# A change to a kernel

A Trainium2 kernel in raw Bass. Each change is traced through the code before it is run; then its result is given, and at the end why.

## The inputs

From the reference program:

~~~python
kernel_name = 'mk_vit_tower_postln_d1_tok_img256_r4_4946d8'
~~~

The reference program's inputs, by name, type and shape:

~~~text
x: float32 [32, 64, 64, 1]
L0_tok_p_w: float32 [3, 32]
L0_tok_p_b: float32 [32]
L0_tok_fw1: float32 [4, 32, 32, 12, 12, 2]
L0_tok_fw2: float32 [4, 32, 32, 12, 12, 2]
L0_tok_w_w: float32 [4, 32, 32]
L0_tok_w_b: float32 [4, 32]
L0_tok_bn_g: float32 [4, 32]
L0_tok_bn_b: float32 [4, 32]
L0_tok_q_w: float32 [32, 1]
L0_tok_q_b: float32 [1]
L0_attn_Wq: float32 [4, 64, 64]
L0_attn_Wk: float32 [4, 64, 64]
L0_attn_Wv: float32 [4, 64, 64]
L0_attn_Wo: float32 [4, 64, 64]
L0_attn_bo: float32 [4, 64]
L0_attn_ln1_g: float32 [4, 64]
L0_attn_ln1_b: float32 [4, 64]
L0_attn_W1: float32 [4, 64, 256]
L0_attn_b1: float32 [4, 256]
L0_attn_W2: float32 [4, 256, 64]
L0_attn_b2: float32 [4, 64]
L0_attn_ln2_g: float32 [4, 64]
L0_attn_ln2_b: float32 [4, 64]
L0_ffn_sW1: float32 [64, 64]
L0_ffn_sb1: float32 [64]
L0_ffn_sW2: float32 [64, 128]
L0_ffn_sb2: float32 [128]
L0_ffn_sW3: float32 [128, 64]
L0_ffn_sb3: float32 [64]
L0_ffn_eW1: float32 [4, 64, 128]
L0_ffn_eb1: float32 [4, 128]
L0_ffn_eW2: float32 [4, 128, 64]
L0_ffn_eb2: float32 [4, 64]
L0_ffn_eW3: float32 [4, 64, 64]
L0_ffn_eb3: float32 [4, 64]
L0_ffn_gW: float32 [64, 4]
L0_ffn_gb: float32 [4]
~~~

## The kernel

This version passes the check below. Parts that the changes do not touch are left out, as marked.

~~~python
import itertools
import numpy as np
import concourse.bass as bass
from concourse import mybir
from contextlib import ExitStack
LAYERS = 4
BATCH = 32
S = 64
CH = 32
MODES = 12
Q = 32
P = 128
PAIRS = BATCH // 2
EPS = 1e-5
T_FWD_Y, T_FRONT_Y, T_FWD_X, T_INV_X, T_INV_Y, T_AVERAGE, T_FIRST, T_PICK, T_SIGN, T_ALL = \
    0, 64, 128, 640, 896, 1024, 1152, 1280, 1312, 1313
W_LIFT, W_CONV, W_PARAMS, W_TURNED = 0, 128, 256, 270
GRID_X, GRID_Y, GRID_ALL = 0, 128, 256
L_X, L_Y, L_PIXELS, L_SPECTRA, L_WEIGHTS, L_TURNED, L_ALL = 0, 128, 256, 512, 560, 608, 736
C_CROSS, C_ENERGY, C_PAIRS, C_SELF, C_SQUARES, C_MEAN, C_ALL = 0, 6, 12, 13, 14, 46, 48
def x_of(layout, quadrant, chunk):
    a, c = chunk // 4, chunk % 4
    return 16 * a + 4 * quadrant + c if layout == 0 else 16 * quadrant + 4 * a + c
def constants():
    two_pi = 2.0 * np.pi / S
    y = np.arange(S)
    ky = np.arange(MODES)
# ... lines 28 to 32 left out
    fwd_y = np.tile(both_y.reshape(2, Q, Q).transpose(1, 0, 2).reshape(Q, 2 * Q), (4, 1))
# ... lines 34 to 38 left out
    for layout in range(2):
# ... lines 40 to 49 left out
    inv_x = np.zeros((2, 2, 2, 2, 16, 2, S))
    for layout in range(2):
# ... lines 52 to 60 left out
        for par in range(2):
            inv_y[t, par, 0:6, 0, t % 2] = (weight * cy).T[par::2]
            inv_y[t, par, 0:6, 1, t % 2] = -(weight * sy).T[par::2]
    average = np.tile(np.eye(CH), (4, 4)) / 4.0
# ... lines 65 to 69 left out
    sign = np.tile(np.repeat([1.0, -1.0], CH), 2)[:, None]
# ... lines 71 to 90 left out
        both = np.einsum("jk,m->jkm", wave_x @ fx, wave_y @ fy)
# ... lines 92 to 106 left out
    for ky in range(MODES):
        pair, par = ky // 2, ky % 2
# ... lines 109 to 135 left out
def tower_layout(x, p_w, p_b, fw1, fw2, w_w, w_b, bn_g, bn_b, q_w, q_b):
# ... lines 137 to 144 left out
    conv = np.tile(w_w.transpose(1, 0, 2).reshape(CH, LAYERS * CH), (4, 1))
# ... lines 146 to 150 left out
    turned_back[0:CH] = np.tile(w_w[LAYERS - 1].T, (1, 4))
    weights = np.concatenate([lift.reshape(P, P), conv, np.tile(params, (4, 1)), turned_back], axis=1)
    lift_rows = np.tile(np.concatenate([p_w.T, p_b[:, None]], axis=1), (4, 1))
    return [np.ascontiguousarray(a) for a in (pixels, turned, weights, lift_rows, modes)]
def tower_kernel(nc, pixels, turned, weights, lift_rows, modes, table, grid, grid_spectra, tower_out):
    f32 = mybir.dt.float32
    ALU = mybir.AluOpType
    ACT = mybir.ActivationFunctionType
    L = LAYERS
    RING = 4
    KW = MODES * 2 * CH
    KYP = MODES // 2
    OCT = 4
    QUADS = 8
    UNITS = 4 * OCT
    FU = PAIRS // 2
    BLK = 16 * 2 * S
    with ExitStack() as ctx:
        def sb(name, shape):
            return ctx.enter_context(nc.sbuf_tensor(name, shape, f32))
        def sem(name):
            return ctx.enter_context(nc.semaphore(name))
        V = sb("V", [P, 16 * BATCH * S])
        MZ = sb("MZ", [P, MODES * 512])
        A = sb("A", [P, 8192])
        r_ky = sb("r_ky", [P, RING * MODES * 2 * CH])
        tab = sb("tab", [P, T_ALL])
        wts = sb("wts", [P, W_TURNED])
        lift_w = sb("lift_w", [P, 4 * CH])
# ... lines 180 to 185 left out
        ps = ctx.enter_context(nc.psum_tensor("ps", [P, 4096], f32))
        fwd_y = tab[:, T_FWD_Y:T_FWD_Y + 2 * Q]
        front_y = tab[:, T_FRONT_Y:T_FRONT_Y + 2 * Q]
        fwd_x = [[tab[:, T_FWD_X + P * (2 * a + r):T_FWD_X + P * (2 * a + r + 1)] for r in range(2)] for a in range(2)]
        inv_x = [tab[:, T_INV_X + P * a:T_INV_X + P * (a + 1)] for a in range(2)]
        inv_y = tab[:, T_INV_Y:T_INV_Y + P]
        sign = tab[:, T_SIGN:T_SIGN + 1]
# ... lines 193 to 195 left out
        conv_w = [wts[:, W_CONV + CH * l:W_CONV + CH * (l + 1)] for l in range(L)]
        w_bias, bn_gain, bn_bias = ([wts[:, W_PARAMS + L * k + l:W_PARAMS + L * k + l + 1] for l in range(L)] for k in range(3))
        q_gain, q_bias = (wts[:, W_PARAMS + 3 * L + i:W_PARAMS + 3 * L + i + 1] for i in range(2))
        Vk = V[:, :].rearrange("p (k n) -> p k n", k=16)
        Vm = V[:, :].rearrange("p (m r n) -> p m r n", m=4, r=4)
        T = [A[:, BLK * i:BLK * (i + 1)] for i in range(3)]
        Y = A[:, 6144:8192]
        G = [A[:, 2048 * i:2048 * (i + 1)] for i in range(4)]
        T3 = A[:, 0:6144].rearrange("p (s k b h c) -> p b h s k c", s=3, k=16, b=2, h=2)
        W = [(r_ky[:, KW * k:KW * (k + 1)] if k < RING else A[:, KW * (k - RING):KW * (k - RING + 1)])
             .rearrange("p (k n) -> p k n", n=2 * CH) for k in range(MODES)]
        l_turned, room = A[:, 6144:7168], A[:, 7168:8192]
        l_spec, l_fixed, l_grid = room[:, 0:192], room[:, 192:576], room[:, 576:576 + 3 * MODES]
        l_waves, l_yt = MZ[:, 4096:4096 + 3 * MODES * CH], MZ[:, 5632:6144]
        grid_x, grid_y = grid_t[:, GRID_X:GRID_X + P], grid_t[:, GRID_Y:GRID_Y + P]
        last_t = r_ky[:, 0:L_ALL]
        tally = stats[:, :, :].rearrange("p n s -> p (n s)")[:, 0:C_ALL]
        weighed = stats[:, :, :].rearrange("p n s -> p (n s)")[:, C_ALL:2 * C_ALL]
        spent = [A[:, 6144:6912], A[:, 6912:7680]]
        z_one, g_one, u_out = A[:, 0:768], A[:, 1024:2048], A[:, 2048:3072]
        def bank(i, n=1):
            return ps[:, 512 * i:512 * (i + n)]
        early = 2 * PAIRS - 3 * FU - KYP
        def squares_in(u):
            return range(early + 3 * u, early + 3 * u + 3)
        late = 2 * PAIRS - KYP
        def half_of_x(quad):
            return 4 * (quad % 2) if quad < 2 else 4 * (1 - quad % 2)
        def half_of_u(q, r):
            return 4 * (r % 2) if q == OCT - 1 else 4 * (r // 2)
        s_const = sem("s_const")
        s_feat = [sem(f"s_feat{q}") for q in range(OCT)]
        s_grid = sem("s_grid")
        s_zero = sem("s_zero")
        s_lift = sem("s_lift")
        s_lyt = sem("s_lyt")
        s_lspec = sem("s_lspec")
        s_min = sem("s_min")
        s_relu = sem("s_relu")
        s_T = sem("s_T")
        s_fy = sem("s_fy")
        s_Y = sem("s_Y")
        s_fx = sem("s_fx")
# ... lines 239 to 241 left out
        s_mix = sem("s_mix")
        s_Z = sem("s_Z")
        s_X = sem("s_X")
        s_G = sem("s_G")
        s_half = sem("s_half")
        s_U = sem("s_U")
# ... lines 248 to 274 left out
        def at_least(eng, s, n):
            if n > 0:
                eng.wait_ge(s, n)
        block = ctx.enter_context(nc.Block())
        @block.sync
        def _(sp):
            sp.dma_start(l_turned, turned).then_inc(s_const, 16)
            sp.dma_start(tab[:, :], table).then_inc(s_const, 16)
            sp.dma_start(wts[:, :], weights[:, 0:W_TURNED]).then_inc(s_const, 16)
            sp.dma_start(l_grid, grid_spectra).then_inc(s_const, 16)
            sp.dma_start(lift_col[:, :], lift_rows).then_inc(s_const, 16)
            def load_modes(l, ky):
                sp.dma_start(W[ky].rearrange("p k n -> p (k n)"), modes[l * MODES + ky]).then_inc(s_rload[ky], 16)
            def load_pixels(q):
                sp.dma_start(Vk[0:P:Q, :, 512 * q:512 * (q + 1)],
                             pixels.rearrange("p (k n) -> p k n", k=16)[:, :, 512 * q:512 * (q + 1)]).then_inc(s_feat[q], 16)
            for ky in range(MODES):
                load_modes(0, ky)
            sp.dma_start(grid_t[:, :], grid[:, 0:GRID_ALL]).then_inc(s_grid, 16)
            for q in range(OCT):
                load_pixels(q)
            for l in range(1, L):
                for ky in range(RING):
                    sp.wait_ge(s_mix, KYP * (l - 1) + ky // 2 + 1)
                    load_modes(l, ky)
                sp.wait_ge(s_fy, FU * l)
                for ky in range(RING, MODES):
                    load_modes(l, ky)
            sp.wait_ge(s_mix, KYP * (L - 1) + 2)
            sp.dma_start(last_t[:, 0:L_TURNED], grid[:, GRID_ALL:]).then_inc(s_last, 16)
            sp.dma_start(last_t[:, L_TURNED:], weights[:, W_TURNED:]).then_inc(s_last, 16)
            rows = tower_out.rearrange("a (r n) -> (a r) n", r=8)
            for h, done in enumerate((s_ua, s_uv)):
                sp.wait_ge(done, 1)
                sp.dma_start(rows[:, 512 * h:512 * (h + 1)], u_out[:, 512 * h:512 * (h + 1)]).then_inc(s_out, 16)
            sp.wait_ge(s_out, 32)
        @block.gpsimd
        def _(pool):
            def negate(l, ky):
                pool.wait_ge(s_rload[ky], 16 * (l + 1))
                nc.gpsimd.tensor_scalar(W[ky][:, :, 0:CH], W[ky][:, :, 0:CH], sign, 0.0, ALU.mult, ALU.add).then_inc(s_rky, 1)
            pool.wait_ge(s_const, 80)
            for l in range(L):
                for ky in range(MODES):
                    negate(l, ky)
# ... lines 320 to 325 left out
                def relu(n):
                    pair = Vk[:, :, P * n:P * (n + 1)]
                    nc.scalar.activation(pair, pair, ACT.Relu, bias=bias, scale=scale).then_inc(s_relu, 1)
                def square(m):
                    act.wait_ge(s_conv, m + 1)
                    nc.scalar.activation(bank(6, 2), bank(6, 2), ACT.Square,
                                         accum_out=tally[:, C_SQUARES + m:C_SQUARES + m + 1]).then_inc(s_square, 1)
                def energy(k):
                    act.wait_ge(s_kept, k + 1)
                    at_least(act, s_energy, k)
                    nc.scalar.activation(spent[1], MZ[:, 1024 * k:1024 * k + 768], ACT.Square,
                                         accum_out=tally[:, C_ENERGY + k:C_ENERGY + k + 1]).then_inc(s_energy, 1)
# ... lines 338 to 377 left out
        def _(dve):
            chain = [0]
            def link(ins):
                chain[0] += 1
                ins.then_inc(s_chain, 1)
                dve.wait_ge(s_chain, chain[0])
            nc.vector.memset(ps[:, :], 0.0).then_inc(s_zero, 1)
            dve.wait_ge(s_const, 80)
            waves = l_waves.rearrange("p (f n) -> p f n", f=3)
# ... lines 387 to 393 left out
            nc.vector.transpose(l_yt.rearrange("p (k i) -> p i k", i=PAIRS),
                                bank(0).rearrange("p (i x) -> p i x", x=Q)).then_inc(s_lyt, 1)
            nc.vector.tensor_copy(lift_w[:, :], bank(2)[:, 0:P]).then_inc(s_lyt, 1)
            dve.wait_ge(s_lspec, 1)
            def lifted(k):
                two = MZ[:, 1024 * k:1024 * (k + 1)]
                link(nc.vector.transpose(two.rearrange("p (n s) -> p n s", s=Q),
                                         l_spec[:, 2 * PAIRS * k:2 * PAIRS * (k + 1)].unsqueeze(2).broadcast_to([P, 2 * PAIRS, CH])))
                for ky in range(2 * k, 2 * k + 2):
                    view = MZ[:, 512 * ky:512 * (ky + 1)].rearrange("p (i s) -> p i s", s=Q)
                    fixed = l_fixed[:, Q * ky:Q * (ky + 1)].unsqueeze(1).broadcast_to([P, PAIRS, Q])
                    nc.vector.scalar_tensor_tensor(out=view, in0=view, scalar=lift_col[:, 0:1], in1=fixed,
                                                   op0=ALU.mult, op1=ALU.add).then_inc(s_min, 1)
            for l in range(L):
                def turn(n):
                    dve.wait_ge(s_relu, PAIRS * (l - 1) + n + 1)
                    if n >= 3:
                        dve.wait_ge(s_fy, FU * (l - 1) + (n - 3) // 2 + 1)
                    nc.vector.transpose(T[n % 3].rearrange("p (k n) -> p k n", k=16), Vk[:, :, P * n:P * (n + 1)]).then_inc(s_T, 1)
                def spectra_y(u, p):
                    dve.wait_ge(s_fy, FU * (l - 1) + u + 1)
                    at_least(dve, s_fx, PAIRS * (l - 1) + 2 * u + p - 1)
                    src = bank(0, 4).rearrange("p (i s k c) -> p s c i k", i=4, s=2, k=8)[:, p]
                    nc.vector.transpose(Y[:, 1024 * p:1024 * (p + 1)].rearrange("p (c i k) -> p c i k", i=4, k=8), src).then_inc(s_Y, 1)
                def spectra_x(u):
                    dve.wait_ge(s_fx, PAIRS * (l - 1) + 2 * u + 2)
                    src = bank(4 + (2 * (u % 2) if l < L - 1 else 0), 2).rearrange("p (i n) -> p i n", i=2)[:, :, 0:MODES * CH]
                    dst = MZ[:, :].rearrange("p (k i s) -> p i k s", i=PAIRS, s=Q)[:, 2 * u:2 * u + 2]
                    nc.vector.transpose(dst, src.rearrange("p i (c k) -> p i k c", c=CH)).then_inc(s_S, 1)
                if l:
                    turn(0)
# ... lines 425 to 432 left out
                def refine():
                    link(nc.vector.reciprocal(small[:, 11:12], small[:, 10:11]))
                    link(nc.vector.tensor_tensor(small[:, 12:13], small[:, 11:12], small[:, 11:12], ALU.mult))
                    link(nc.vector.tensor_tensor(small[:, 13:14], small[:, 12:13], small[:, 9:10], ALU.mult))
                    link(nc.vector.tensor_scalar(small[:, 12:13], small[:, 13:14], -0.5, 1.5, ALU.mult, ALU.add))
                    link(nc.vector.tensor_tensor(small[:, 13:14], small[:, 12:13], small[:, 11:12], ALU.mult))
                    link(nc.vector.tensor_tensor(small[:, 0:1], small[:, 13:14], bn_gain[l], ALU.mult))
                if l == L - 1:
                    link(nc.vector.memset(tally[:, C_PAIRS:C_SELF + 1], 0.0))
                    def product(a, b, n, rows, at):
                        return nc.vector.scalar_tensor_tensor(out=spent[0][rows, 0:n], in0=a, scalar=1.0, in1=b, op0=ALU.mult, op1=ALU.mult,
                                                              accum_out=tally[rows, at:at + 1])
                    for k in range(KYP):
                        dve.wait_ge(s_mix, KYP * l + k + 1)
                        kept = MZ[:, 1024 * k:1024 * k + 768]
                        nc.vector.tensor_copy(kept.rearrange("p (h n) -> p h n", h=2),
                                              bank(2 * (k % 2), 2).rearrange("p (h n) -> p h n", h=2)[:, :, 0:384]).then_inc(s_kept, 1)
                        dve.wait_ge(s_kept, k + 1)
                        if k:
                            dve.wait_ge(s_Z, KYP * l + k + 1)
                        nc.vector.scalar_tensor_tensor(out=spent[0].rearrange("p (h n) -> p h n", h=2),
                                                       in0=bank(4, 2).rearrange("p (h n) -> p h n", h=2)[:, :, 0:384], scalar=1.0,
                                                       in1=kept.rearrange("p (h n) -> p h n", h=2), op0=ALU.mult, op1=ALU.mult,
                                                       accum_out=tally[:, C_CROSS + k:C_CROSS + k + 1]).then_inc(s_Z, 1)
                        if k == 0:
                            dve.wait_ge(s_Z, KYP * l + 1)
                            low = slice(0, 64)
                            link(product(MZ[low, 32:384], MZ[low, 416:768], 352, low, C_PAIRS))
                            link(product(MZ[low, 0:32], MZ[low, 0:32], 32, low, C_SELF))
                            nc.vector.reduce_sum(tally[:, C_MEAN:C_MEAN + 1], bank(4)[:, 0:32], mybir.AxisListType.X)
                            nc.vector.reduce_sum(tally[:, C_MEAN + 1:C_MEAN + 2], MZ[:, 0:32], mybir.AxisListType.X).then_inc(s_Z, 1)
                    dve.wait_ge(s_last, 32)
                    dve.wait_ge(s_energy, KYP)
                    dve.wait_ge(s_square, 2 * PAIRS)
                    dve.wait_ge(s_Z, KYP * l + KYP + 1)
                    link(nc.vector.tensor_tensor(weighed, tally, last_t[:, L_WEIGHTS:L_WEIGHTS + C_ALL], ALU.mult))
                    nc.vector.reduce_sum(small[:, 2:3], weighed[:, 0:C_MEAN], mybir.AxisListType.X)
# ... lines 470 to 498 left out
                    nc.vector.tensor_scalar(u_out[:, 512:1024], bank(5), small[:, 14:15], None, ALU.add).then_inc(s_uv, 1)
                    break
                if l == 0:
                    for k in range(3):
                        lifted(k)
                for k in range(KYP):
                    if l == 0 and k + 3 < KYP:
                        lifted(k + 3)
                    dve.wait_ge(s_mix, KYP * l + k + 1)
                    src = bank(2 * (k % 4), 2).rearrange("p (h j b) -> p b h j", h=2, b=BATCH)
                    dst = MZ[:, 1024 * k:1024 * (k + 1)].rearrange("p (b h j) -> p b h j", h=2, j=16)
                    nc.vector.transpose(dst, src).then_inc(s_Z, 1)
                def spread_x(quad):
                    dve.wait_ge(s_X, QUADS * l + quad + 1)
                    if quad >= 4:
                        dve.wait_ge(s_U, 2 * (UNITS * l + 4 * (quad // 2 - 1)))
                    nc.vector.transpose(G[quad % 4].rearrange("p (x o) -> p x o", o=CH),
                                        bank(half_of_x(quad), 4).rearrange("p (s x) -> p x s", x=S)).then_inc(s_G, 1)
                def moments(q, r):
                    dve.wait_ge(s_V, 2 * (UNITS * l + 4 * q + r + 1))
                    for m in range(4):
                        last = nc.vector.bn_stats(stats[:, 16 * q + 4 * r + m, :], Vm[:, m, r, 512 * q:512 * (q + 1)])
                    last.then_inc(s_stats, 1)
                spread_x(0)
                spread_x(1)
                for q in range(OCT):
                    if q + 1 < OCT:
                        spread_x(2 * q + 2)
                    moments(q, 0)
                    moments(q, 1)
                    if q + 1 < OCT:
                        spread_x(2 * q + 3)
                    moments(q, 2)
# ... lines 532 to 548 left out
        def _(pe):
# ... lines 550 to 563 left out
            for l in range(L):
                layout = l % 2
                def forward_y(u):
# ... lines 567 to 569 left out
                    for yh in range(2):
                        for j in range(4):
                            for i in range(4):
                                rows = slice(Q * i, Q * (i + 1))
                                last = nc.tensor.matmul(bank(i)[Q * j:Q * (j + 1), :].rearrange("p (s k c) -> p s k c", s=2, k=8),
                                                        fwd_y[rows, Q * yh:Q * (yh + 1)],
                                                        T3[rows, j // 2, yh, slots, 8 * (j % 2):8 * (j % 2) + 8, :],
                                                        start=yh == 0, stop=yh == 1, tile_position=(Q * i, Q * j))
                    last.then_inc(s_fy, 1)
                def forward_x(u, p):
                    pe.wait_ge(s_Y, PAIRS * (l - 1) + 2 * u + p + 1)
                    at_least(pe, s_S, FU * (l - 1) + (u - 1 if l < L - 1 else u))
                    y = Y[:, 1024 * p:1024 * (p + 1)].rearrange("p (c s) -> p c s", s=Q)
                    pair = 1 - p if u % 3 == 1 else p
                    for ri in range(2):
                        last = nc.tensor.matmul(bank(4 + (2 * (u % 2) if l < L - 1 else 0) + pair)[:, 0:MODES * CH], fwd_x[layout][ri],
                                                y[:, :, MODES * ri:MODES * (ri + 1)], start=ri == 0, stop=ri == 1)
                    last.then_inc(s_fx, 1)
                def convolve(m):
                    n = m // 2
                    pe.wait_ge(s_relu, PAIRS * (l - 1) + n + 1)
                    at_least(pe, s_square, m)
                    for j in range(4):
                        for ii in range(2):
                            rows = slice(Q * (2 * (m % 2) + ii), Q * (2 * (m % 2) + ii + 1))
                            last = nc.tensor.matmul(bank(6 + ii)[Q * j:Q * (j + 1), :].rearrange("p (k n) -> p k n", k=4), conv_w[l][rows, :],
                                                    Vk[rows, 4 * j:4 * (j + 1), P * n:P * (n + 1)], start=True, stop=True,
                                                    tile_position=(rows.start, Q * j))
                    last.then_inc(s_conv, 1)
                if l:
# ... lines 600 to 603 left out
                    forward_y(0)
                    for u in range(FU):
                        between = squares_in(u) if l == L - 1 else ()
                        forward_x(u, 0)
                        for m in between[0:1]:
                            convolve(m)
                        forward_x(u, 1)
                        for m in between[1:2]:
                            convolve(m)
                        if u + 1 < FU:
                            forward_y(u + 1)
                        for m in between[2:3]:
                            convolve(m)
                    pe.wait_ge(s_S, FU * l)
                else:
                    pe.wait_ge(s_lyt, 2)
                ring = 4 if l < L - 1 else 2
                for k in range(KYP):
                    if l == 0:
                        pe.wait_ge(s_min, 2 * k + 2)
                    pe.wait_ge(s_rky, l * MODES + 2 * k + 2)
                    if l == L - 1:
                        at_least(pe, s_kept, k - 1)
                    elif k >= 4:
                        pe.wait_ge(s_Z, KYP * l + k - 3)
                    for kx in range(MODES):
                        for par in range(2):
                            for kxh in range(2):
                                rows = slice(64 * kxh, 64 * (kxh + 1))
                                ky = 2 * k + par
                                src = MZ[rows, 512 * ky:512 * (ky + 1)].rearrange("p (i s) -> p i s", s=Q)[:, :, 2 * kx:2 * kx + 2]
                                out = bank(2 * (k % ring) + kxh)[64 * par:64 * (par + 1), BATCH * kx:BATCH * (kx + 1)]
                                last = nc.tensor.matmul(out.rearrange("p (i b) -> p i b", b=2),
                                                        W[ky][rows, kx, :], src, start=True, stop=True, tile_position=(64 * kxh, 64 * par))
                    if l == L - 1:
                        convolve(late + k)
                        if k:
                            pe.wait_ge(s_Z, KYP * l + k + 1)
                        for par in range(2):
                            for kxh in range(2):
                                for ri in range(2):
                                    rows = slice(Q * (2 * kxh + ri), Q * (2 * kxh + ri + 1))
                                    at = Q * (2 * par + ri)
                                    ky = 2 * k + par
                                    src = MZ[rows, 512 * ky:512 * (ky + 1)].rearrange("p (i k b) -> p k i b", i=PAIRS, b=2)[:, 0:MODES]
                                    last = nc.tensor.matmul(bank(4 + kxh)[at:at + Q, 0:384].rearrange("p (k i b) -> p k i b", i=PAIRS, b=2),
                                                            conv_w[l][rows, :], src, start=True, stop=True, tile_position=(rows.start, at))
                    last.then_inc(s_mix, 1)
                if l == L - 1:
                    break
                def inverse_x(quad):
                    base = half_of_x(quad)
                    if l == 0:
                        at = 512 * base + P * KYP
                        nc.tensor.matmul(ps[:, at:at + P], lift_w[0:64, :], grid_x[0:64, :], start=True, stop=True, tile_position=(0, 0))
                    for k in range(KYP):
                        for par in range(2):
                            rows = slice(64 * par, 64 * (par + 1))
                            at = 512 * (base + 2 * par) + P * k
                            last = nc.tensor.matmul(ps[:, at:at + P], MZ[rows, 1024 * k + P * quad:1024 * k + P * (quad + 1)],
                                                    inv_x[layout][rows, :], start=True, stop=True, tile_position=(64 * par, 0))
                    last.then_inc(s_X, 1)
                def unit(q, r):
                    base = half_of_u(q, r)
                    kernel, depth, back = (conv_w[l], Q, inv_y) if l else (lift_w[:, 0:CH], 1, grid_y)
                    def inverse_y(step):
                        for quad in range(2):
                            for h in range(2):
                                rows = slice(64 * h, 64 * (h + 1))
                                i = ((0, 2, 1, 3), (1, 3, 0, 2))[h][step]
                                x = Q * (16 * i + 4 * r)
                                at = 512 * (base + i) + 256 * quad + P * h
                                last = nc.tensor.matmul(ps[:, at:at + P], G[(2 * q + quad) % 4][rows, x:x + P], back[rows, :],
                                                        start=False, stop=step >= 2 and quad == 1, tile_position=(64 * h, 0))
                        return last
                    done = 2 * (UNITS * l + 4 * q + r)
                    for j in range(4):
                        for i in range(4):
                            rows = slice(Q * i, Q * i + depth)
                            nc.tensor.matmul(bank(base + i)[Q * j:Q * (j + 1), :], kernel[rows, :],
                                             Vm[rows, j, r, 512 * q:512 * (q + 1)], start=True, stop=False,
                                             tile_position=(Q * i, Q * j))
                    inverse_y(0).then_inc(s_half, 1)
                    inverse_y(1).then_inc(s_half, 1)
                    pe.wait_ge(s_half, done + 1)
                    inverse_y(2).then_inc(s_U, 1)
                    pe.wait_ge(s_half, done + 2)
                    inverse_y(3).then_inc(s_U, 1)
                pe.wait_ge(s_Z, KYP * (l + 1))
                if l == 0:
                    pe.wait_ge(s_grid, 16)
                inverse_x(0)
                inverse_x(1)
                for q in range(OCT):
                    more = q + 1 < OCT
                    if l == 0:
                        pe.wait_ge(s_feat[q], 16)
                    pe.wait_ge(s_G, QUADS * l + 2 * q + 2)
                    unit(q, 0)
                    if more:
                        at_least(pe, s_V, 2 * (UNITS * l + 4 * q))
                        inverse_x(2 * q + 2)
                    pe.wait_ge(s_V, 2 * (UNITS * l + 4 * q + (1 if more else 0)))
                    unit(q, 1)
                    if more:
                        pe.wait_ge(s_G, QUADS * l + 2 * q + 3)
                    else:
                        pe.wait_ge(s_V, 2 * (UNITS * l + 4 * q + 1))
                    unit(q, 2)
                    pe.wait_ge(s_V, 2 * (UNITS * l + 4 * q + 2))
                    if more:
                        inverse_x(2 * q + 3)
                        pe.wait_ge(s_V, 2 * (UNITS * l + 4 * q + 3))
                    unit(q, 3)
                pe.wait_ge(s_bn, 3 * l + 1)
                nc.tensor.matmul(bank(0)[:, 0:2], average, small[:, 2:4], start=True, stop=True).then_inc(s_avg, 1)
                pe.wait_ge(s_bn, 3 * l + 2)
                nc.tensor.matmul(bank(1)[:, 0:1], average, small[:, 4:5], start=True, stop=True).then_inc(s_avg, 1)
            def warm(n):
                for _ in range(n):
                    nc.tensor.matmul(bank(7), first, tab[:, 0:512], start=True, stop=True)
# ... lines 725 to 730 left out
            nc.tensor.matmul(bank(7)[:, 0:1], last_t[0:Q, L_TURNED:], small[0:Q, 15:16], start=True, stop=True,
                             tile_position=(0, 0)).then_inc(s_wp, 1)
            pe.wait_ge(s_masks, 1)
            for k in range(KYP):
                for kxh in range(2):
                    at = Q * (k % 4)
                    last = nc.tensor.matmul(bank(kxh)[at:at + 8, 0:384], m_spectra[:, 8 * k:8 * (k + 1)],
                                            MZ[:, 1024 * k + 384 * kxh:1024 * k + 384 * (kxh + 1)],
                                            start=k < 4, stop=k >= 4 or k in (2, 3), tile_position=(0, at))
            last.then_inc(s_one, 1)
            def pixels_of(h, ks):
                for k in ks:
                    for b in range(2):
                        for kh in range(2):
                            at = 64 * b + Q * kh
                            nc.tensor.matmul(bank(4 + h)[at:at + Q, :], m_pixels[:, Q * k:Q * (k + 1)],
                                             Vk[:, 8 * kh + k, 512 * (2 * h + b):512 * (2 * h + b + 1)],
                                             start=k == 0, stop=False, tile_position=(0, at))
            def waves_of(h):
                nc.tensor.matmul(bank(4 + h), last_t[:, L_X:L_X + P], g_one[:, 512 * h:512 * (h + 1)],
                                 start=False, stop=True).then_inc(s_u0, 1)
# ... lines 752 to 773 left out
DEPTH = 4
EMB = 64
HEADS = 8
DH = EMB // HEADS
FF = 4 * EMB
TILES = BATCH * S // P
GROUPS = 4
GT = TILES // GROUPS
GP = GT // 2
GH = GT * HEADS
GW = GT * EMB
EXPERTS = 4
HID = 128
# ... lines 787 to 793 left out
        for par in range(2):
# ... lines 795 to 811 left out
    for par in range(2):
        rows = slice(EMB * par, EMB * (par + 1))
# ... lines 814 to 833 left out
def token_constants():
    own = np.kron(np.eye(2 * HEADS), np.ones((DH, DH)))
    mean = np.kron(np.eye(2), np.full((EMB, 1), 1.0 / EMB))
    prefer = np.tile(np.arange(EXPERTS, 0.0, -1.0), (P, 1))
    natural = np.zeros((2, 2, 4, 8, 2, 4, 2, 8))
    for b, kh, i, k in itertools.product(range(2), range(2), range(4), range(8)):
        natural[b, kh, i, k, b, i, kh, k] = 1.0
    return np.concatenate([np.eye(P), own, np.eye(P) - np.kron(np.eye(2), np.full((EMB, EMB), 1.0 / EMB)), mean, prefer,
                           natural.reshape(P, P)], axis=1).astype(np.float32)
def token_kernel(nc, tower_out, layers, mixture, table, out):
    f32 = mybir.dt.float32
    ALU = mybir.AluOpType
    ACT = mybir.ActivationFunctionType
    X_AXIS = mybir.AxisListType.X
    SCALE = DH ** -0.25
    G = GROUPS
    NX = TILES * EMB
    with ExitStack() as ctx:
        def sb(name, shape):
            return ctx.enter_context(nc.sbuf_tensor(name, shape, f32))
        def sem(name):
            return ctx.enter_context(nc.semaphore(name))
# ... lines 856 to 863 left out
        ks = sb("ks", [P, NX])
# ... lines 865 to 882 left out
        ps = ctx.enter_context(nc.psum_tensor("tps", [P, 4096], f32))
# ... lines 884 to 887 left out
        def bank(g, i, at=0, n=GW):
            return ps[:, 512 * (2 * g + i) + at:512 * (2 * g + i) + at + n]
        def part(a, g, k=1):
            return a[:, k * GW * g:k * GW * (g + 1)]
        def stat(i, g):
            return st[:, i, GT * g:GT * (g + 1)]
# ... lines 894 to 970 left out
        MC = [23, 24, 25, 26, 35, 36, 37, 38]
        HALF = NX // 2
        def mbank(i, n=HALF):
            return ps[:, 512 * (i % 8):512 * (i % 8) + n]
        def hidden_1(i):
            e = (i // 2) % 4
            bias = wm[:, E_B1 + e:E_B1 + e + 1] if i < 16 else wm[:, E_SB1:E_SB1 + 1]
            return h1[:, HALF * i:HALF * (i + 1)], bias
        def hidden_2(i):
            ep = (i // 2) % 2
            bias = wm[:, E_SB2:E_SB2 + 1] if 4 <= i < 8 else wm[:, E_B2 + ep:E_B2 + ep + 1]
            return h2[:, HALF * i:HALF * (i + 1)], bias
        first_v = [i for i in range(18) if i % 2 and i >= 9]
        second_v = [5, 7]
        def taken(owned, n):
            v = sum(i < n for i in owned)
            return v, n - v
        block = ctx.enter_context(nc.Block())
        @block.sync
        def _(sp):
            for g in range(G):
                rows = tower_out.rearrange("a (r n) -> (a r) n", r=8)
                sp.dma_start(part(u0, g), rows[:, GW * g:GW * (g + 1)]).then_inc(s_u[g], 16)
            for l in range(1, DEPTH):
                sp.dma_start(wl[:, l, :], layers[l]).then_inc(s_wl[l], 16)
            sp.dma_start(wm[:, :], mixture).then_inc(s_wm, 16)
            for h in range(2):
                sp.wait_ge(s_nrm, h + 1)
                for b in range(2):
                    rows, at = slice(S * b, S * (b + 1)), BATCH // 2 * h + 8 * b
                    sp.dma_start(out[at:at + 8].rearrange("t x y -> x t y"),
                                 nrm[rows, HALF * h:HALF * (h + 1)].rearrange("p (t y) -> p t y", y=S)).then_inc(s_done, 16)
            sp.wait_ge(s_done, 64)
        @block.gpsimd
        def _(pool):
            for l in range(DEPTH):
                for which in range(2):
                    pool.wait_ge(s_wl[l], 16)
                    for g in range(G):
                        pool.wait_ge(s_h0, (2 * l + which) * G + g + 1)
                        gain, bias = (wl[:, l, W_LN + 2 * which + i:W_LN + 2 * which + i + 1] for i in range(2))
                        nc.gpsimd.tensor_scalar(part(hT, g), part(h0T, g), gain, bias, ALU.mult, ALU.add).then_inc(s_h, 1)
            for g in range(G):
                pool.wait_ge(s_x, (2 * DEPTH - 2) * G + g + 1)
                nc.gpsimd.tensor_tensor(part(zb, g), part(xT, g), part(u0T, g), ALU.add).then_inc(s_zb, 1)
        @block.scalar
        def _(act):
# ... lines 1018 to 1023 left out
            def deviation(n, ready, done):
                for g in range(G):
                    act.wait_ge(ready, n * G + g + 1)
                    nc.scalar.activation(dev[:, GT * g:GT * (g + 1)], bank(g, 0, 0, GT), ACT.Sqrt,
                                         bias=tiny[:, 0:1]).then_inc(done, 1)
            loads = [0]
            def preload(f):
                loads[0] += 1
                nc.scalar.activation(tiny[:, 1 + loads[0]:2 + loads[0]], tiny[:, 0:1], f)
            def square(l, which):
                for g in range(G):
                    n = 2 * l + which
                    if n:
                        act.wait_ge(s_x, (n - 1) * G + g + 1)
                    else:
                        act.wait_ge(s_u0T, g + 1)
                    nc.scalar.activation(part(sqT, g), part(xT if n else u0T, g), ACT.Square).then_inc(s_sq, 1)
            for l in range(DEPTH):
                preload(ACT.Sqrt)
# ... lines 1043 to 1045 left out
                for g in range(G):
                    act.wait_ge(s_ks, l * G + g + 1)
                    nc.scalar.activation(part(ke, g), part(ks, g), ACT.Exp, scale=SCALE).then_inc(s_ke, 1)
                    act.wait_ge(s_qs, l * G + g + 1)
                    nc.scalar.activation(part(qe, g), part(qs, g), ACT.Exp, scale=SCALE).then_inc(s_qe, 1)
# ... lines 1051 to 1101 left out
        def _(dve):
            chain = [0]
            def link(ins):
                chain[0] += 1
                ins.then_inc(s_link, 1)
                dve.wait_ge(s_link, chain[0])
# ... lines 1108 to 1112 left out
            def centre_layer(l):
                dve.wait_ge(s_wl[l], 16)
                wo = wl[:, l, W_O:W_O + P].rearrange("p (a e) -> p a e", e=EMB)
                w2 = wl[:, l, W_2:W_2 + P].rearrange("p (a e) -> p a e", e=EMB)
                for i, w in enumerate((wo, w2)):
                    total = wsum[:, l, 2 * i:2 * i + 2]
                    link(nc.vector.reduce_sum(total, w, X_AXIS))
                    last = nc.vector.scalar_tensor_tensor(out=w, in0=total.unsqueeze(2).broadcast_to([P, 2, EMB]), scalar=-1.0 / EMB,
                                                          in1=w, op0=ALU.mult, op1=ALU.add)
                    last.then_inc(s_wcen, 1)
            def scaled(l, which):
                for g in range(G):
                    n = 2 * l + which
                    dve.wait_ge(s_ln, n * G + g + 1)
                    nc.vector.reciprocal(rdev[:, GT * g:GT * (g + 1)], dev[:, GT * g:GT * (g + 1)]).then_inc(s_r, 1)
                for g in range(G):
                    dve.wait_ge(s_rb, n * G + g + 1)
                    nc.vector.tensor_tensor(part(h0T, g), part(xT if n else u0T, g), bank(g, 0), ALU.mult).then_inc(s_h0, 1)
            def residual(l, which, done, b):
                for g in range(G):
                    dve.wait_ge(done, l * G + g + 1)
                    last_one = l == DEPTH - 1 and which
                    if last_one:
                        dve.wait_ge(s_zb, g + 1)
                    nc.vector.scalar_tensor_tensor(out=part(xT, g), in0=bank(g, b), scalar=bcol[:, 2 * l + which:2 * l + which + 1],
                                                   in1=part(zb if last_one else xT if l or which else u0T, g),
                                                   op0=ALU.add, op1=ALU.add).then_inc(s_x, 1)
            def centre_mixture():
                dve.wait_ge(s_wm, 16)
                third = [(wm[:, at:at + EMB * n].rearrange("p (n c) -> p n c", c=EMB), n) for at, n in ((E_3, 2), (E_S3, 1), (E_B3, 8))]
                for i, (w, n) in enumerate(third):
                    total = st[:, i, 0:n]
                    link(nc.vector.reduce_sum(total, w, X_AXIS))
                    nc.vector.scalar_tensor_tensor(out=w, in0=total.unsqueeze(2).broadcast_to([P, n, EMB]), scalar=-1.0 / EMB,
                                                   in1=w, op0=ALU.mult, op1=ALU.add).then_inc(s_scen, 1)
# ... lines 1148 to 1205 left out
            def gate(i):
                return gates[:, i, :].rearrange("p (t e) -> p t e", e=EXPERTS)
            def spread(i):
                return st[:, i, :].unsqueeze(2).broadcast_to(te)
# ... lines 1210 to 1219 left out
            def pick_first(values, best, top, chosen):
                link(nc.vector.tensor_tensor(gate(4), gate(values), spread(best), ALU.is_ge))
                link(nc.vector.tensor_tensor(gate(4), gate(4), prefer.unsqueeze(1).broadcast_to(te), ALU.mult))
                link(nc.vector.reduce_max(st[:, top, :], gate(4), X_AXIS))
                link(nc.vector.tensor_tensor(gate(chosen), gate(4), spread(top), ALU.is_ge))
# ... lines 1225 to 1267 left out
        def _(pe):
# ... lines 1269 to 1277 left out
            def warm(n):
                for _ in range(n):
                    nc.tensor.matmul(bank(0, 1, GW), centre, cst[:, 0:GW], start=True, stop=True)
            def token_variance(g):
                for t in range(GP):
                    last = nc.tensor.matmul(bank(g, 0, 2 * t, 2), part(sqT, g)[:, P * t:P * (t + 1)], mean, start=True, stop=True)
                return last
            def spread_over_features(g):
                for t in range(GP):
                    for par in range(2):
                        r = rdev[:, GT * g + 2 * t + par:GT * g + 2 * t + par + 1].broadcast_to([P, EMB])
                        last = nc.tensor.matmul(bank(g, 0, P * t, P)[EMB * par:EMB * (par + 1), :], r, ident, start=True, stop=True)
                return last
            def variance(l, which):
                n = 2 * l + which
                for g in range(G):
                    pe.wait_ge(s_sq, n * G + g + 1)
                    token_variance(g).then_inc(s_var, 1)
                for g in range(G):
                    pe.wait_ge(s_r, n * G + g + 1)
                    spread_over_features(g).then_inc(s_rb, 1)
# ... lines 1299 to 1378 left out
            def free_after(v_sem, a_sem, owned, n):
                v, a = taken(owned, n)
                if v:
                    pe.wait_ge(v_sem, v)
                if a:
                    pe.wait_ge(a_sem, a)
            def freed(at):
                was = at - 8
                if was in M2:
                    free_after(s_m2v, s_m2a, second_v, M2.index(was) + 1)
                elif was in MC:
                    pe.wait_ge(s_hs, MC.index(was) + 1)
                elif was == MT:
                    pe.wait_ge(s_coT, 1)
                elif was >= 0:
                    free_after(s_m1v, s_m1a, first_v, was + 1)
# ... lines 1395 to 1421 left out
            def second_layer(i):
                half, ep, par = i // 8, (i // 2) % 2, i % 2
                freed(M2[i])
                free_after(s_m1v, s_m1a, first_v, 8 * half + 4 * ep + 2 + par + 1)
                for e2 in range(2):
                    e = 2 * ep + e2
                    src = 8 * half + 2 * e + par
                    last = nc.tensor.matmul(mbank(M2[i])[EMB * e2:EMB * (e2 + 1), :], wm[:, E_2 + EMB * e:E_2 + EMB * (e + 1)],
                                            h1[:, HALF * src:HALF * (src + 1)], start=True, stop=True)
                last.then_inc(s_m2, 1)
            def shared_second(i):
                half, par = (i - 4) // 2, i % 2
                rows = slice(EMB * par, EMB * (par + 1))
                freed(M2[i])
                free_after(s_m1v, s_m1a, first_v, 17 + half)
                nc.tensor.matmul(mbank(M2[i]), wm[rows, E_S2:E_S2 + P], h1[rows, HALF * (16 + half):HALF * (17 + half)],
                                 start=True, stop=True, tile_position=(EMB * par, 0)).then_inc(s_m2, 1)
            def tile_of(half, par, n):
                return 8 * half + 2 * n + par
# ... lines 1441 to 1492 left out
_TOWER = ["p_w", "p_b", "fw1", "fw2", "w_w", "w_b", "bn_g", "bn_b", "q_w", "q_b"]
_ATTN = ["Wq", "Wk", "Wv", "Wo", "bo", "ln1_g", "ln1_b", "W1", "b1", "W2", "b2", "ln2_g", "ln2_b"]
_FFN = ["sW1", "sb1", "sW2", "sb2", "sW3", "sb3", "eW1", "eb1", "eW2", "eb2", "eW3", "eb3", "gW", "gb"]
def kernel(**inputs):
# ... lines 1497 to 1500 left out
    def given(prefix, names):
        return {n: _np.asarray(inputs[prefix + n]) for n in names}
# ... lines 1503 to 1514 left out
    a = {k: nc.dram_tensor(k, v.shape, f32, kind="ExternalInput").ap() for k, v in arrays.items()}
    out = nc.dram_tensor("out_dram", (BATCH, S, S), f32, kind="ExternalOutput").ap()
    scratch = nc.dram_tensor("tower_out", (16, PAIRS * 512), f32, kind="Internal").ap()
# ... lines 1518 to 1523 left out
~~~

## The check

Each version is built for the chip and then run in the instruction-level simulator with its race detector on. The run must end, and the outputs must be finite and agree with the reference within bounds. A version can fail by a data race, a semaphore race, a deadlock, NaN or inf, wrong values, a read of memory that it has not written, or a refusal by the build. The simulator fills memory that was never written with NaN and refuses most reads of bytes that still belong to an earlier tile.

## Change 1, to the kernel above

~~~diff
--- before.py
+++ after.py
@@ -202,7 +202,8 @@
         Y = A[:, 6144:8192]
         G = [A[:, 2048 * i:2048 * (i + 1)] for i in range(4)]
         T3 = A[:, 0:6144].rearrange("p (s k b h c) -> p b h s k c", s=3, k=16, b=2, h=2)
-        W = [(r_ky[:, KW * k:KW * (k + 1)] if k < RING else A[:, KW * (k - RING):KW * (k - RING + 1)])
+        place = (3, 4, 0, 1, 2, 5, 6, 7)
+        W = [(r_ky[:, KW * k:KW * (k + 1)] if k < RING else A[:, KW * place[k - RING]:KW * (place[k - RING] + 1)])
              .rearrange("p (k n) -> p k n", n=2 * CH) for k in range(MODES)]
         l_turned, room = A[:, 6144:7168], A[:, 7168:8192]
         l_spec, l_fixed, l_grid = room[:, 0:192], room[:, 192:576], room[:, 576:576 + 3 * MODES]
@@ -220,9 +221,9 @@
             return range(early + 3 * u, early + 3 * u + 3)
         late = 2 * PAIRS - KYP
         def half_of_x(quad):
-            return 4 * (quad % 2) if quad < 2 else 4 * (1 - quad % 2)
+            return 4 * (1 - quad % 2) if quad < 2 else 4 * (quad % 2)
         def half_of_u(q, r):
-            return 4 * (r % 2) if q == OCT - 1 else 4 * (r // 2)
+            return 4 * (1 - r % 2) if q == OCT - 1 else 4 * (1 - r // 2)
         s_const = sem("s_const")
         s_feat = [sem(f"s_feat{q}") for q in range(OCT)]
         s_grid = sem("s_grid")
@@ -297,8 +298,11 @@
                 for ky in range(RING):
                     sp.wait_ge(s_mix, KYP * (l - 1) + ky // 2 + 1)
                     load_modes(l, ky)
+                sp.wait_ge(s_fy, FU * l - 1)
+                for ky in range(RING, RING + 2):
+                    load_modes(l, ky)
                 sp.wait_ge(s_fy, FU * l)
-                for ky in range(RING, MODES):
+                for ky in range(RING + 2, MODES):
                     load_modes(l, ky)
             sp.wait_ge(s_mix, KYP * (L - 1) + 2)
             sp.dma_start(last_t[:, 0:L_TURNED], grid[:, GRID_ALL:]).then_inc(s_last, 16)
@@ -505,7 +509,7 @@
                     if l == 0 and k + 3 < KYP:
                         lifted(k + 3)
                     dve.wait_ge(s_mix, KYP * l + k + 1)
-                    src = bank(2 * (k % 4), 2).rearrange("p (h j b) -> p b h j", h=2, b=BATCH)
+                    src = bank(2 * (k % 2), 2).rearrange("p (h j b) -> p b h j", h=2, b=BATCH)
                     dst = MZ[:, 1024 * k:1024 * (k + 1)].rearrange("p (b h j) -> p b h j", h=2, j=16)
                     nc.vector.transpose(dst, src).then_inc(s_Z, 1)
                 def spread_x(quad):
@@ -617,22 +621,38 @@
                     pe.wait_ge(s_S, FU * l)
                 else:
                     pe.wait_ge(s_lyt, 2)
-                ring = 4 if l < L - 1 else 2
+                def grid_of(quad):
+                    at = 512 * half_of_x(quad) + P * KYP
+                    nc.tensor.matmul(ps[:, at:at + P], lift_w[0:64, :], grid_x[0:64, :], start=True, stop=True, tile_position=(0, 0))
+                def inverse_x(quad, ks):
+                    base = half_of_x(quad)
+                    for k in ks:
+                        for par in range(2):
+                            rows = slice(64 * par, 64 * (par + 1))
+                            at = 512 * (base + 2 * par) + P * k
+                            last = nc.tensor.matmul(ps[:, at:at + P], MZ[rows, 1024 * k + P * quad:1024 * k + P * (quad + 1)],
+                                                    inv_x[layout][rows, :], start=True, stop=True, tile_position=(64 * par, 0))
+                    return last
+                def whole_inverse_x(quad):
+                    if l == 0:
+                        grid_of(quad)
+                    inverse_x(quad, range(KYP)).then_inc(s_X, 1)
                 for k in range(KYP):
                     if l == 0:
                         pe.wait_ge(s_min, 2 * k + 2)
                     pe.wait_ge(s_rky, l * MODES + 2 * k + 2)
                     if l == L - 1:
                         at_least(pe, s_kept, k - 1)
-                    elif k >= 4:
-                        pe.wait_ge(s_Z, KYP * l + k - 3)
+                    elif k >= 2:
+                        pe.wait_ge(s_Z, KYP * l + k - 1)
+                        inverse_x(0, range(k - 2, k - 1))
                     for kx in range(MODES):
                         for par in range(2):
                             for kxh in range(2):
                                 rows = slice(64 * kxh, 64 * (kxh + 1))
                                 ky = 2 * k + par
                                 src = MZ[rows, 512 * ky:512 * (ky + 1)].rearrange("p (i s) -> p i s", s=Q)[:, :, 2 * kx:2 * kx + 2]
-                                out = bank(2 * (k % ring) + kxh)[64 * par:64 * (par + 1), BATCH * kx:BATCH * (kx + 1)]
+                                out = bank(2 * (k % 2) + kxh)[64 * par:64 * (par + 1), BATCH * kx:BATCH * (kx + 1)]
                                 last = nc.tensor.matmul(out.rearrange("p (i b) -> p i b", b=2),
                                                         W[ky][rows, kx, :], src, start=True, stop=True, tile_position=(64 * kxh, 64 * par))
                     if l == L - 1:
@@ -651,18 +671,6 @@
                     last.then_inc(s_mix, 1)
                 if l == L - 1:
                     break
-                def inverse_x(quad):
-                    base = half_of_x(quad)
-                    if l == 0:
-                        at = 512 * base + P * KYP
-                        nc.tensor.matmul(ps[:, at:at + P], lift_w[0:64, :], grid_x[0:64, :], start=True, stop=True, tile_position=(0, 0))
-                    for k in range(KYP):
-                        for par in range(2):
-                            rows = slice(64 * par, 64 * (par + 1))
-                            at = 512 * (base + 2 * par) + P * k
-                            last = nc.tensor.matmul(ps[:, at:at + P], MZ[rows, 1024 * k + P * quad:1024 * k + P * (quad + 1)],
-                                                    inv_x[layout][rows, :], start=True, stop=True, tile_position=(64 * par, 0))
-                    last.then_inc(s_X, 1)
                 def unit(q, r):
                     base = half_of_u(q, r)
                     kernel, depth, back = (conv_w[l], Q, inv_y) if l else (lift_w[:, 0:CH], 1, grid_y)
@@ -683,26 +691,31 @@
                             nc.tensor.matmul(bank(base + i)[Q * j:Q * (j + 1), :], kernel[rows, :],
                                              Vm[rows, j, r, 512 * q:512 * (q + 1)], start=True, stop=False,
                                              tile_position=(Q * i, Q * j))
+                    if q == r == 0:
+                        pe.wait_ge(s_G, QUADS * l + 2)
                     inverse_y(0).then_inc(s_half, 1)
                     inverse_y(1).then_inc(s_half, 1)
                     pe.wait_ge(s_half, done + 1)
                     inverse_y(2).then_inc(s_U, 1)
                     pe.wait_ge(s_half, done + 2)
                     inverse_y(3).then_inc(s_U, 1)
-                pe.wait_ge(s_Z, KYP * (l + 1))
+                pe.wait_ge(s_Z, KYP * (l + 1) - 1)
+                inverse_x(0, range(KYP - 2, KYP - 1))
                 if l == 0:
                     pe.wait_ge(s_grid, 16)
-                inverse_x(0)
-                inverse_x(1)
+                    grid_of(0)
+                pe.wait_ge(s_Z, KYP * (l + 1))
+                inverse_x(0, range(KYP - 1, KYP)).then_inc(s_X, 1)
+                whole_inverse_x(1)
                 for q in range(OCT):
                     more = q + 1 < OCT
                     if l == 0:
                         pe.wait_ge(s_feat[q], 16)
-                    pe.wait_ge(s_G, QUADS * l + 2 * q + 2)
+                    pe.wait_ge(s_G, QUADS * l + (2 * q + 2 if q else 1))
                     unit(q, 0)
                     if more:
                         at_least(pe, s_V, 2 * (UNITS * l + 4 * q))
-                        inverse_x(2 * q + 2)
+                        whole_inverse_x(2 * q + 2)
                     pe.wait_ge(s_V, 2 * (UNITS * l + 4 * q + (1 if more else 0)))
                     unit(q, 1)
                     if more:
@@ -712,7 +725,7 @@
                     unit(q, 2)
                     pe.wait_ge(s_V, 2 * (UNITS * l + 4 * q + 2))
                     if more:
-                        inverse_x(2 * q + 3)
+                        whole_inverse_x(2 * q + 3)
                         pe.wait_ge(s_V, 2 * (UNITS * l + 4 * q + 3))
                     unit(q, 3)
                 pe.wait_ge(s_bn, 3 * l + 1)
~~~

### Trace

1. The hunks in order.
- W: `place = (3, 4, 0, 1, 2, 5, 6, 7)` moves W[4..11] inside A[0:6144].
- `half_of_x` and `half_of_u`: PSUM halves 0-3 and 4-7 are exchanged.
- Sync queue: W[4], W[5] of layer l load at s_fy >= 8l-1, the rest at 8l.
- DVE: the mix result is transposed out of `bank(2 * (k % 2), 2)`, banks 0-3 only.
- PE mix loop: ring of 2 for every layer; below the last layer, at k>=2 it waits s_Z and issues `inverse_x(0, range(k - 2, k - 1))`. `inverse_x` takes ks, with `grid_of` and `whole_inverse_x` beside it.
- `unit`: a new s_G wait before inverse_y when q == r == 0. The tail of inverse_x(0) is split around two s_Z waits, and the first s_G wait drops from 2 to 1.

2. Do the new W slots overlap each other? KW = 768. W[4] is A[2304:3072], W[5] 3072:3840, W[6] 0:768, W[7] 768:1536, W[8] 1536:2304, W[9] 3840:4608, W[10] 4608:5376, W[11] 5376:6144. The tuple is a permutation of 0..7, and DMA, negate and mix all go through `W[ky]`. They are disjoint and end at 6144, below l_turned and Y.

3. Are W[4] and W[5] loaded over live T data? BLK = 2048, so T[0]=0:2048, T[1]=2048:4096, T[2]=4096:6144. Both weights lie inside T[1]. `turn(n)` writes T[n % 3]: n=12→T0, 13→T1, 14→T2, 15→T0. forward_y(u) consumes pairs 2u and 2u+1, so u=6 takes slots 0,1 and u=7 takes 2,0. The `slots` line is left out, but `pair = 1 - p if u % 3 == 1` matches a stepped 0,2 slice for u=7. For l=1 the wait is s_fy >= 7, for l=3 it is 23: u=6 of that layer is complete, its turn(13) came before it, and nothing writes T[1] afterwards.

4. Could the stepped read of slots 0 and 2 by forward_y(7) count as touching slot 1? Turn(4) writes T[1] after waiting only for s_fy of u=(4-3)//2=0, while forward_y(1) reads slots 2,0 in the same form. That is the same pair of accesses, DVE in place of DMA, so the stepped pattern is resolved by its bytes.

5. Do later writers in A meet the moved weights? spread_x(0) writes G[0]=0:2048, over W[6], W[7] and part of W[8]. It waits s_X >= 8l+1, which is raised by the k=5 part of inverse_x(0), issued after every mix. The Trainium skill's TensorE page says matmuls start and complete in program order, so all mix reads are over. Pool's negates are ordered before the mixes by s_rky. In the last layer `spent` starts at 6144, and z_one, g_one and u_out lie in A[0:3072]. z_one's writers are partly unseen, but the last layer's spectra chain follows s_Z of all mixes.

6. The negate queue: Pool waits s_rload[4] >= 16(l+1), a semaphore of its own per ky. An early arrival of W[4] only lets Pool run sooner, on bytes of T[1] that are already free. PE's `s_rky >= 12l + 2k + 2` still counts the same in-order stream.

7. Mix ring of 2 for l<3. k=0 writes banks 0,1; k=1 banks 2,3. At k=2 PE waits s_Z >= 6l+1, transpose 0 done, banks 0,1 free. At k=5 it waits 6l+4, transpose 3 done, banks 2,3 free. DVE reads `2 * (k % 2)`, the same banks. Deadlock? DVE's transpose 0 needs s_mix 6l+1, issued at k=0. In layer 0 s_min for k=3 comes from lifted(3), traced before the s_mix wait of DVE trip 0, and lifted(5) comes before the wait of trip 2. There is no cycle.

8. Early inverse_x(0): at k=2 it reads MZ[0:128] of block 0, at k=3 block 1, k=4 block 2, k=5 block 3. Then s_Z 6l+5 allows block 4, and 6l+6 block 5. Each block is read after its transpose, and all six blocks appear once. The destination is half 4: par 0 in banks 4,5, par 1 in banks 6,7. DVE is reading banks 0-3, so there is no PSUM collision. Each matmul is start=True and stop=True on its own columns, so bits cleared by one `first_mm` harm no open group.

9. Is half 4 free at k=2? For l=1,2 forward_x used banks 4-7, read by spectra_x; `pe.wait_ge(s_S, FU * l)` stands before the loop. For l=0 the early lines are partly left out. s_min >= 2 implies s_lspec, so l_spec was already evacuated. The passing kernel's k=2 and k=3 mixes wrote banks 4-7 with the same antecedent. `inv_x` needs s_const, which covers the table.

10. grid_of(0): waits s_grid 16, writes columns 768:896 of half 4 (bank 5), disjoint from k=4,5 at 512:768. lift_w came through s_lyt 2. Later grid_of calls follow it in PE order. Row tiles: grid_of and inverse k=5 par 0 both use row tile 0 in bank 5, par 1 uses bank 7, so different row tiles do not share a bank.

11. Columns never written by inverse_x (768:1024 of each pair of banks) are read by spread_x. The whole PSUM is memset to 0.0 at the start and later holds finite values. The printed `inv_y` fill covers 0:6 of each par only, so stale rows meet zero. The mix transpose reads columns 384:512 of banks 0-3, finite in the same way.

12. First units. unit(0,0) now waits s_G 8l+1: spread_x(0) has read half 4, and unit(0,0) writes `half_of_u` = 4. DVE's spread_x(1) may be reading half 0, different banks. inverse_y needs G[1], and `pe.wait_ge(s_G, QUADS * l + 2)` precedes inverse_y(0). Its s_X 8l+2 was raised by whole_inverse_x(1), before the q loop, so no hang. inverse_x(2) goes to half 0 after that same wait.

13. Steady state, q=1: unit r0 half 4, inverse_x(4) half 0, unit r1 half 4, unit r2 half 0, inverse_x(5) half 4, unit r3 half 0. This is the old order with halves exchanged, under the same s_V and s_G counts. q=3: units in 4,0,4,0, with s_V 2(16l+12) before r1, 2(16l+13) before r2, 2(16l+14) before r3. The mirror holds. The evacuating lines are left out, but their names come from the same `half_of_u`.

14. An asymmetry: the average matmuls still write banks 0 and 1, and unit(3,3) now ends in half 0 instead of 4. Is it evacuated? `s_bn >= 3l+1` follows the final moments, which wait s_V 2(16l+16), both halves of the last unit. Closed by that chain. forward_y(0) of the next layer in banks 0-3 depends on relu, which needs the averages' result.

15. Last layer: its ring was already 2, its waits on s_kept are unchanged, and the break comes before any inverse_x. The new functions are defined there but unused, and `between`/convolve stay on banks 6,7.

16. Weighing: no fault was found. The riskiest access is the early DMA into T[1] during forward_y(7), closed by `sp.wait_ge(s_fy, FU * l - 1)` and by turn(13) being the last user. Next is the average in bank 0 after unit(3,3), closed through s_bn and s_V. Forecast: the version should pass, with what doubt remains lying in the evacuating lines left out.

Verdict before the run: it passes the check (chance of passing: 91 in 100).

### Result

The version passed the check. It also gave the right result on a Trainium2 chip.

## Why change 1 passed

A near version failed with a data race:

~~~text
PsumBankConflict: PSUM bank conflict (core 0): PE WRITE(ps) and the earlier DVE READ(ps) both use PSUM bank 4, partitions 0-31, and nothing orders them: the earlier instruction is DVE instruction #43 and engine PE is only synchronized with DVE instructions through #34.
Prior Instruction I-647 : DVE StreamTranspose wait:S[s_X]>=4 out=[dt.float32@A_set+6144:[[8192, 128], [1, 2048]]] in=[dt.float32@ps_set+2048:[[4096, 128], [1, 64], [64, 32]]]  update:S[s_G]++1
[cut]
~~~

From that version to this one:

~~~diff
--- before.py
+++ after.py
@@ -692,6 +692,6 @@
                                              Vm[rows, j, r, 512 * q:512 * (q + 1)], start=True, stop=False,
                                              tile_position=(Q * i, Q * j))
-                    if r == 0:
-                        pe.wait_ge(s_G, QUADS * l + 2 * q + 2)
+                    if q == r == 0:
+                        pe.wait_ge(s_G, QUADS * l + 2)
                     inverse_y(0).then_inc(s_half, 1)
                     inverse_y(1).then_inc(s_half, 1)
@@ -712,5 +712,5 @@
                     if l == 0:
                         pe.wait_ge(s_feat[q], 16)
-                    pe.wait_ge(s_G, QUADS * l + 2 * q + 1)
+                    pe.wait_ge(s_G, QUADS * l + (2 * q + 2 if q else 1))
                     unit(q, 0)
                     if more:
~~~

The easiest break is the relaxed first wait on `s_G`. `unit(q, 0)` writes PSUM through its convolution matmuls before `inverse_y`, so the banks must already be free.

For q=0, `half_of_u(0, 0)` is 4. `spread_x(0)` reads half 4 and `spread_x(1)` reads half 0. Count 1 therefore frees the destination, and within `unit(0, 0)` count 2 is needed only for the data in G[1], which the wait under `if q == r == 0:` supplies.

For q=1 the unit still writes half 4, but `spread_x(2)` reads half 0 and `spread_x(3)` reads half 4. The wait must be 4 before the first matmul, and `(2 * q + 2 if q else 1)` gives it.

The near version waited only `2 * q + 1` (3 at q=1) before the unit and moved 2q+2 behind the convolution matmuls. Its message fits this: a DVE transpose waiting `s_X` >= 4, reading at ps+2048 (bank 4) and writing A+6144 (G[3]), is `spread_x(3)` of layer 0. The PE writer is not identified by id; it is likely a convolution matmul of `unit(1, 0)`.

The deciding rule, from the message and the Trainium skill's PSUM page, is that two engines' accesses to one bank and quadrant need an order. The old kernel waited for 2q+2 before every `unit(q, 0)`.

The trace in hindsight. The forecast was right. Step 12 decided the q=0 relaxation: half 4 is free at count 1 and G[1] is awaited later. Step 13 covered q=1 only by "under the same s_V and s_G counts", without naming `spread_x(3)` in half 4, the pair that raced in the near version; step 16 ranked other accesses as riskiest. Step 1 is false in "moves W[4..11]": only W[4] to W[8] move, while W[9] to W[11] keep places 5, 6 and 7. Steps 3, 9, 11, 13 and 14 leaned in part on left-out lines: `slots`, the early first-layer lines, the table fill and the evacuations. The pass shows no race or wrong value from these, and the chip run gave right results.

To carry over. When a wait is split so that matmuls start before their later operands are ready, compute for each loop trip which PSUM half the early matmuls write and which pending read still uses it; the first trip may tolerate a lower count than the rest.
